# A change to a kernel

A Trainium2 kernel in raw Bass. Each change is traced through the code before it is run; then its result is given, and at the end why.

## The inputs

The reference program's inputs, by name, type and shape:

~~~text
x: float32 [16, 256, 256]
ctx_1024: float32 [16, 256, 256]
mask_BxS2_bk0: bool [16, 256]
mask_1x1xSxS2_ik0: int32 [1, 1, 256, 256]
g_xattn: float32 [4]
g_ffn: float32 [4]
L0_xattn_ln_x_g: float32 [256]
L0_xattn_ln_x_b: float32 [256]
L0_xattn_ln_l_g: float32 [256]
L0_xattn_ln_l_b: float32 [256]
L0_xattn_Wq: float32 [256, 1024]
L0_xattn_Wkv: float32 [256, 2048]
L0_xattn_Wout: float32 [1024, 256]
L0_xattn_ln_o_g: float32 [256]
L0_xattn_ln_o_b: float32 [256]
L0_ffn_Wq: float32 [256, 256]
L0_ffn_bq: float32 [256]
L0_ffn_Wk: float32 [256, 256]
L0_ffn_bk: float32 [256]
L0_ffn_Wv: float32 [256, 256]
L0_ffn_bv: float32 [256]
L0_ffn_Wp: float32 [256, 256]
L0_ffn_bp: float32 [256]
L0_ffn_Wr: float32 [15, 256]
L0_ffn_br: float32 [15]
L0_ffn_Ws: float32 [2, 256]
L0_ffn_bs: float32 [2]
L0_ffn_temperature: float32 [16, 1, 1]
L0_ffn_query_embedding: float32 [16, 1, 16]
L1_xattn_W_out: float32 [256, 256]
L1_xattn_b_out: float32 [256]
L1_ffn_gate_w: float32 [256, 32]
L1_ffn_shared_gate_w: float32 [256, 512]
L1_ffn_shared_up_w: float32 [256, 512]
L1_ffn_shared_down_w: float32 [512, 256]
L1_ffn_routed_gate_w: float32 [32, 256, 512]
L1_ffn_routed_up_w: float32 [32, 256, 512]
L1_ffn_routed_down_w: float32 [32, 512, 256]
L2_xattn_w_sim: float32 [768]
L2_xattn_b_sim: float32 [1]
L2_xattn_W_qv: float32 [1024, 256]
L2_xattn_b_qv: float32 [256]
L2_ffn_Win: float32 [256, 64]
L2_ffn_bin_: float32 [64]
L2_ffn_W1: float32 [64, 16]
L2_ffn_b1: float32 [64, 16]
L2_ffn_W2: float32 [64, 16]
L2_ffn_b2: float32 [64]
L2_ffn_Wout: float32 [64, 256]
L2_ffn_bout: float32 [256]
L3_xattn_w_out: float32 [256, 256]
L3_xattn_b_out: float32 [256]
L3_ffn_router_w: float32 [32, 256]
L3_ffn_router_bias: float32 [32]
L3_ffn_gate_w: float32 [32, 128, 256]
L3_ffn_up_w: float32 [32, 128, 256]
L3_ffn_down_w: float32 [32, 256, 128]
L3_ffn_sgate_w: float32 [512, 256]
L3_ffn_sup_w: float32 [512, 256]
L3_ffn_sdown_w: float32 [256, 512]
~~~

## The kernel

This version passes the check below. Parts that the changes do not touch are left out, as marked.

~~~python
from contextlib import ExitStack
import concourse.bass as bass
from concourse import mybir
P = 128
F32 = mybir.dt.float32
BF16 = mybir.dt.bfloat16
F16 = mybir.dt.float16
I32 = mybir.dt.int32
U32 = mybir.dt.uint32
U8 = mybir.dt.uint8
ALU = mybir.AluOpType
ACT = mybir.ActivationFunctionType
# ... lines 13 to 17 left out
EXPERTS = 32
# ... lines 19 to 21 left out
ACCS = 2
class Rotation:
# ... lines 24 to 27 left out
    def slot(self, name):
        return self.n[name] % self.slots
    def full(self, name):
        return self.full_sem[self.slot(name)]
    def taken(self, name):
        return self.taken_sem[self.slot(name)]
    def count(self, name):
        return self.n[name] // self.slots + 1
    def wait_room(self, pe, name):
        if self.count(name) > 1:
            pe.wait_ge(self.taken(name), self.count(name) - 1)
    def wait_full(self, eng, name):
        eng.wait_ge(self.full(name), self.count(name))
    def wait_taken(self, eng, name):
        eng.wait_ge(self.taken(name), self.count(name))
# ... lines 43 to 59 left out
def build(nc, a, out, B, stages):
    T = 2 * B
# ... lines 62 to 64 left out
    with top:
        def sb(ctx, name, shape, dt=F32):
            return ctx.enter_context(nc.sbuf_tensor(name, shape, dt))
# ... lines 68 to 72 left out
        ident = sb(top, "ident", [P, P])
# ... lines 74 to 77 left out
        ring = top.enter_context(nc.psum_tensor("ring", [P, RING, 1024], F32))
        acc = top.enter_context(nc.psum_tensor("acc", [P, ACCS, 512], F32))
        e_iota = sb(top, "e_iota", [P, EXPERTS])
        ones = sb(top, "ones", [P, P], BF16)
        earlier = sb(top, "earlier", [P, P], BF16)
# ... lines 83 to 88 left out
        def start_over(used):
            numbers = range(min(used), max(used) + 1)
            nc.gpsimd.dma_reset(numbers)
            nc.gpsimd.sem_clear(numbers)
# ... lines 93 to 132 left out
        def route_logits(dve, link, r, bank, bank_taken, count):
# ... lines 134 to 136 left out
            else:
                dve.tensor_tensor(r.logits[:], lg, r.bias[:].unsqueeze(1).to_broadcast([P, 2, EXPERTS]), ALU.add).then_inc(bank_taken, 1)
# ... lines 139 to 162 left out
        def route_count(pe, r, b, bank):
            for t in range(2):
                pe.matmul(bank[:, EXPERTS * t:EXPERTS * t + EXPERTS], earlier[:], r.pairs[:, t, :], start=True, stop=False, skip_group_check=True)
                ins = pe.matmul(bank[:, EXPERTS * t:EXPERTS * t + EXPERTS], ones[:], r.so_far[:, 2 * b + t, :], start=False, stop=True,
                                skip_group_check=True)
# ... lines 168 to 176 left out
        def on(b):
            return 0 <= b < B
# ... lines 179 to 185 left out
        if "A" in stages:
            with ExitStack() as ph:
# ... lines 188 to 239 left out
                places = [(B, p) for p in range(4, 40)] + [(B + 1, p) for p in range(24)]
                fill = {place: units[len(units) * n // len(places):len(units) * (n + 1) // len(places)] for n, place in enumerate(places)}
# ... lines 242 to 277 left out
                with Stage() as ctx:
# ... lines 279 to 323 left out
                    block = open_block(ctx)
# ... lines 325 to 353 left out
                    def _(sp):
# ... lines 355 to 413 left out
                    def _(pool):
# ... lines 415 to 422 left out
                        pool.memset(ident[:], 0.0).then_inc(made, 1)
# ... lines 424 to 433 left out
                        pool.iota(e_iota[:], [[1, EXPERTS]], base=0, channel_multiplier=0, allow_small_or_imprecise_dtypes=True).then_inc(made, 1)
# ... lines 435 to 460 left out
                    def _(pe):
# ... lines 462 to 809 left out
                    def _(act):
# ... lines 811 to 1001 left out
                    def _(dve):
# ... lines 1003 to 1307 left out
        def expert_layer(r, HW, gate, w_experts, first, early, finish):
# ... lines 1309 to 1316 left out
            with ExitStack() as ph:
# ... lines 1318 to 1333 left out
                if finish:
# ... lines 1335 to 1339 left out
                    block_row = s_("block_row", [P, 2 * P], I32)
# ... lines 1341 to 1344 left out
                if not finish:
# ... lines 1346 to 1353 left out
                WS = WN - D if finish else WN
                we = s_("we", [P, WB, WS])
                if finish:
# ... lines 1357 to 1362 left out
                if finish:
                    yk = s_("yk", [P, YB, K, D])
                    shares = s_("gated_shares", [P, K, T])
                ring_order = [("sgu", u, i) for u in range(first, early) for i in range(4)] + [("x", 0)]
                for u in range(NB):
                    ring_order += [("x", u + 1)] * (u + 1 < NB) + [("gu", u)]
                ring_order += [("sgu", u, i) for u in range(early, G) for i in range(4)] * finish
                acc_order = [("total",), ("inverse",)] + [("dn", t) for t in range(4 * first, 4 * early)] + [("y", u) for u in range(6)] + [("places",)] * finish
                acc_order += [("y", u) for u in range(6, NB)]
                acc_order += [("dn", t) for t in range(4 * early, T)] * finish
                with Stage() as ctx:
# ... lines 1374 to 1385 left out
                    if finish:
# ... lines 1387 to 1397 left out
                    block = open_block(ctx)
                    @block.sync
                    def _(sp):
                        if finish:
                            sp.dma_start(wd[:], w_experts[0:E, :, WS:WN].rearrange("e p n -> p e n")).then_inc(downs_loaded, 16)
                        if finish:
# ... lines 1404 to 1413 stand in the diff
                                  .then_inc(loaded[u % XB], 16)
                                if u >= WB:
                                    rg.wait_full(sp, ("gu", u - WB))
                                sp.dma_start(we[:, u % WB, :], w_experts[bass.ds(n // T, 1), :, 0:WS].rearrange("o p n -> (o p) n")).then_inc(weighted[u % WB], 16)
                            for i in range(XB):
# ... lines 1419 to 1430 left out
                        else:
                            sp.wait_ge(experts_ready, 1)
                            for u in range(NB):
                                e = sp.value_load(block_expert[u % P:u % P + 1, u // P:u // P + 1], min_val=0, max_val=E - 1)
# ... lines 1435 to 1437 left out
                            for u in range(first + 2, G):
# ... lines 1439 to 1442 left out
                    @block.gpsimd
                    def _(pool):
                        pool.iota(starts[:], [[P * P, 2]], base=0, channel_multiplier=P, allow_small_or_imprecise_dtypes=True).then_inc(consts, 1)
                        pool.memset(scan_ones[:], 1.0).then_inc(consts, 1)
                        if not finish:
# ... lines 1448 to 1450 left out
                        else:
# ... lines 1452 to 1463 left out
                            ac.wait_taken(pool, ("places",))
# ... lines 1465 to 1468 left out
                        if not finish:
# ... lines 1470 to 1475 left out
                    @block.tensor
                    def _(pe):
                        name = ("total",)
                        pe.matmul(acc[:, ac.slot(name), 0:E], ones[:], r.so_far[:, T, :], start=True, stop=True).then_inc(ac.full(name), 1)
                        def find_tokens(c):
                            name = ("inverse",)
                            pe.wait_ge(pairs_made, c + 1)
                            for i in range(PAIR):
                                n = PAIR * c + i
                                ins = pe.matmul(acc[:, ac.slot(name), 0:NB], by_place[:, c % 2, i, :], by_block[:, c % 2, i, :],
                                                start=(n == 0), stop=(n == PAIR * chunks - 1), skip_group_check=True)
                            ins.then_inc(pairs_used if c < chunks - 1 else ac.full(name), 1)
                        def shared_in(u, i):
                            name = ("sgu", u, i)
                            rg.wait_room(pe, name)
                            for j in range(2):
                                for c in range(C):
                                    ins = pe.matmul(ring[:, rg.slot(name), 512 * j:512 * j + 512],
                                                    ws[:, 1024 * j + 512 * c + P * i:1024 * j + 512 * c + P * i + P],
                                                    xt[u % 2][:, c, :], start=(c == 0), stop=(c == C - 1))
# ... lines 1496 to 1505 stand in the diff
                            ins.then_inc(ac.full(name), 1)
                        if finish:
                            for i in range(2):
                                shared_in(first, i)
# ... lines 1510 to 1512 left out
                            for c in range(2):
                                ins = pe.matmul(acc[:, ac.slot(name), P * c:P * c + P], ones32[:], spread[:, c, :], start=True, stop=True,
                                                skip_group_check=True)
                            ins.then_inc(ac.full(name), 1)
                            for i in range(2, 4):
                                shared_in(first, i)
                        else:
                            for n in range(8):
                                shared_in(first + n // 4, n % 4)
                                for c in range(chunks * n // 8, chunks * (n + 1) // 8):
                                    find_tokens(c)
                            for u in range(first + 2, early + 2):
# ... lines 1525 to 1528 left out
                        def rows(u):
                            pe.wait_ge(loaded[u % XB], 16 * (u // XB + 1))
                            rg.wait_room(pe, ("x", u))
                            for c in range(C):
                                ins = pe.transpose(ring[:, rg.slot(("x", u)), c * P:(c + 1) * P], xg[:, u % XB, c * P:(c + 1) * P], ident[:])
                            ins.then_inc(rg.full(("x", u)), 1)
                        def gate_up(u):
# ... lines 1536 to 1538 left out
                            for j in range(2):
                                for i in range(I):
                                    for c in range(C):
                                        w0 = C * HW * j + HW * c + P * i
                                        ins = pe.matmul(ring[:, rg.slot(("gu", u)), UP * j + P * i:UP * j + P * i + P], we[:, u % WB, w0:w0 + P],
                                                        xgt[:, u % 2, c, :], start=(c == 0), stop=(c == C - 1), skip_group_check=True)
                            ins.then_inc(rg.full(("gu", u)), 1)
                        def down(u):
                            if finish:
                                e = pe.value_load(block_expert[u % P:u % P + 1, u // P:u // P + 1], min_val=0, max_val=E - 1)
                            rg.wait_taken(pe, ("gu", u))
                            ac.wait_room(pe, ("y", u))
                            for i in range(I):
                                w0 = 2 * C * HW + D * i
                                w = wd[:, bass.ds(e, 1), :].rearrange("p o n -> p (o n)") if finish else we[:, u % WB, w0:w0 + D]
                                ins = pe.matmul(acc[:, ac.slot(("y", u)), 0:D], hid[:, u % 2, P * i:P * i + P], w,
                                                start=(i == 0), stop=(i == I - 1))
                            ins.then_inc(ac.full(("y", u)), 1)
                        if finish:
                            for i in range(4):
                                shared_out(4 * first + i)
# ... lines 1560 to 1562 left out
                        for u in range(NB):
# ... lines 1564 to 1568 left out
                            if finish and u == 6:
                                pe.wait_ge(places_cast, 1)
                                ac.wait_room(pe, ("places",))
                                for c in range(2):
                                    ins = pe.transpose(acc[:, ac.slot(("places",)), P * c:P * c + P], place_f[:, c, :], ident[:])
                                ins.then_inc(ac.full(("places",)), 1)
                        down(NB - 1)
                        if finish:
                            for u in range(early, G):
                                if u >= first + 2:
                                    pe.wait_ge(xt_loaded[u % 2], 16 * ((u - first - 2) // 2 + 1))
# ... lines 1580 to 1586 left out
                    def _(act):
                        def shared_silu(n):
# ... lines 1589 to 1592 left out
                            act.activation(shared_sil[:, n % 2, :], ring[:, rg.slot(name), 0:512], ACT.Silu).then_inc(shared_silued, 1)
# ... lines 1594 to 1598 left out
                        def put_rows(u):
# ... lines 1600 to 1602 left out
                            act.activation(yb[:, u % XB, :], acc[:, ac.slot(("y", u)), 0:D], ACT.Copy).then_inc(ac.taken(("y", u)), 1)
# ... lines 1604 to 1606 left out
                        for u in range(NB):
# ... lines 1608 to 1610 left out
                            act.activation(sil[:, u % 2, :], ring[:, rg.slot(("gu", u)), 0:HW], ACT.Silu).then_inc(silued, 1)
# ... lines 1612 to 1620 left out
                    def _(dve):
                        link = chain(dve, linked)
                        def starts_of_experts():
                            name = ("total",)
                            ac.wait_full(dve, name)
                            dve.wait_ge(consts, 3 if finish else 5)
                            dve.tensor_scalar(padded[:, 0, :], acc[:, ac.slot(name), 0:E], float(P - 1), None, ALU.add).then_inc(ac.taken(name), 1)
# ... lines 1628 to 1633 left out
                        def places():
                            dve.tensor_copy(count16[:], count[:])
                            dve.scalar_tensor_tensor(out=token[:], in0=token[:], scalar=0.0, in1=token[:], op0=ALU.is_ge, op1=ALU.add)
                            for k in range(K):
                                link(dve.tensor_tensor(looked[:], r.chosen[:, k, :, :], padded[:, 2, :].unsqueeze(1).to_broadcast([P, T, E]), ALU.mult))
                                link(dve.tensor_reduce(slotf[:, k, :], looked[:], AX.X, ALU.add))
                            link(dve.tensor_tensor(r.slots[:], slotf[:], r.rank[:], ALU.add))
                            dve.tensor_scalar(slot_parts[:, 0, :, :], r.slots[:].bitcast(I32), P - 1, None, ALU.bitwise_and)
                            link(dve.tensor_scalar(slot_parts[:, 1, :, :], r.slots[:].bitcast(I32), 7, None, ALU.arith_shift_right))
                            link(dve.tensor_copy(partf[:], slot_parts[:]))
                        def experts_of_blocks():
# ... lines 1645 to 1650 left out
                            if finish:
# ... lines 1652 to 1655 left out
                                dve.tensor_scalar(block_u32[:], block_n[:], float((EXPERTS + 1) * T - 1), None, ALU.min).then_inc(numbered, 1)
# ... lines 1657 to 1677 left out
                        def shared_hidden(n):
                            name = ("sgu", n // 4, n % 4)
                            dve.wait_ge(shared_silued, n - 4 * first + 1)
# ... lines 1681 to 1725 left out
                        for u in range(NB):
# ... lines 1727 to 1731 left out
                            if finish and u == 7:
                                ac.wait_full(dve, ("places",))
                                dve.tensor_copy(place[:], acc[:, ac.slot(("places",)), 0:2 * P]).then_inc(ac.taken(("places",)), 1)
# ... lines 1735 to 1761 left out
        def scatter_place(pool, b, t, k, scattered):
            pool.indirect_dma_start(out=cell_place, out_offset=bass.IndirectOffsetOnAxis(ap=rd.slots[:, k, 2 * b + t:2 * b + t + 1], axis=0),
                                    in_=rd.places[:, k, 2 * b + t:2 * b + t + 1], in_offset=None).then_inc(scattered, 16)
        if "C" in stages:
            with ExitStack() as ph:
# ... lines 1767 to 1799 left out
                neg_mask_t = sb(ph, "c_neg_mask_t", [P, 2, 256], BF16)
                ident_bf = sb(ph, "c_ident_bf", [P, P], BF16)
# ... lines 1802 to 1826 left out
                places = [(-4, 7)] * 7 + [(-3, q) for q in range(1, 8)] + [(-2, q) for q in range(1, 8)] + [(-1, q) for q in range(1, 5)]
                fill = {}
# ... lines 1829 to 1858 left out
                with Stage() as ctx:
# ... lines 1860 to 1903 left out
                    block = open_block(ctx)
# ... lines 1905 to 1920 left out
                    def xbank(name):
                        return ring[:, 2, 512 * xr.slot(name):512 * xr.slot(name) + 512]
# ... lines 1923 to 1927 left out
                    def _(sp):
# ... lines 1929 to 1978 left out
                    @block.gpsimd
                    def _(pool):
# ... lines 1981 to 1990 left out
                        pool.tensor_copy(ident_bf[:], ident[:]).then_inc(made, 1)
                        pool.iota(rd.places[:], [[1, rd.K], [rd.K * P, T]], base=0, channel_multiplier=rd.K).then_inc(places_made, 1)
                        pool.wait_ge(places_made, 1)
                        def places(b, n):
                            if 0 <= b < B - 1:
                                for t in range(2):
                                    scatter_place(pool, b, t, n, places_scattered)
                        def scatter(b, n):
                            if 0 <= b < B - 1:
                                pool.wait_ge(e_placed, b + 1)
                                for t in range(2):
                                    scatter_rows(pool, b, t, n, x_e[b % 3], e_scattered[b % 3])
                        for i in range(-4, B + 4):
                            if on(i + 2):
# ... lines 2005 to 2022 stand in the diff
                            pool.wait_ge(e_scattered[j], 16 * 2 * rd.K * ((B - 2 - j) // 3 + 1))
                    @block.tensor
                    def _(pe):
                        def shared(i, q):
                            for name in filled(i, q):
                                if name[0] == "dn":
# ... lines 2029 to 2035 left out
                                    for n in range(4):
                                        ins = pe.matmul(vbank[:, 256 * (t % 2):256 * (t % 2) + 256], hidden[:, m % 2, n, P * (t % 4):P * (t % 4) + P],
                                                        ws[:, 2048 + D * n:2048 + D * n + D], start=(n == 0), stop=(n == 3), skip_group_check=True)
                                    if t % 2 == 1:
                                        ins.then_inc(vr.full(full), 1)
                                else:
# ... lines 2042 to 2045 left out
                                    for c in range(C):
                                        w0 = 1024 * j + 512 * c + P * n
                                        ins = pe.matmul(gslot(full)[:, 512 * j:512 * j + 512], ws[:, w0:w0 + P], xt[m % 2][:, c, :],
                                                        start=(c == 0), stop=(c == C - 1), skip_group_check=True)
                                    if j == 1:
                                        ins.then_inc(gr.full(full), 1)
                        def late(i, q):
                            for name in late_fill.get((i, q), []):
                                xr.wait_room(pe, name)
                                if name[0] == "zd":
# ... lines 2056 to 2058 left out
                                    for n in range(4):
                                        ins = pe.matmul(xbank(name)[:, 0:256], late_hidden[g % 2][:, n, P * t:P * t + P],
                                                        ws[:, 2048 + D * n:2048 + D * n + D], start=(n == 0), stop=(n == 3), skip_group_check=True)
                                else:
# ... lines 2063 to 2067 left out
                                    for c in range(C):
                                        ins = pe.matmul(xbank(name), ws[:, w0 + 512 * c + P * n:w0 + 512 * c + P * n + P], xt[g % 2][:, c, :],
                                                        start=(c == 0), stop=(c == C - 1), skip_group_check=True)
                                ins.then_inc(xr.full(name), 1)
                        def turn_mask():
                            pe.wait_ge(masked, 1)
                            gr.wait_room(pe, ("mask",))
                            for k in range(2):
                                for t in range(2):
                                    ins = pe.transpose(gslot(("mask",))[:, 256 * k + P * t:256 * k + P * t + P], neg_mask[:, t, k * P:(k + 1) * P], ident[:])
                            ins.then_inc(gr.full(("mask",)), 1)
                        def x_turn(b):
                            pe.wait_ge(x_normed, b + 1)
                            xr.wait_room(pe, ("cN", b))
                            for c in range(C):
                                for t in range(2):
                                    ins = pe.transpose(xbank(("cN", b))[:, 256 * c + P * t:256 * c + P * t + P], normed[:, t, c * P:(c + 1) * P], ident[:])
                            ins.then_inc(xr.full(("cN", b)), 1)
                        def x_row_sim(b):
                            xr.wait_taken(pe, ("cN", b))
                            xr.wait_room(pe, ("simc", b))
                            for t in range(2):
                                for c in range(C):
                                    ins = pe.matmul(xbank(("simc", b))[:, t:t + 1], feats[:, c, t * P:(t + 1) * P], sim_cols[:, 0, c:c + 1],
# ... lines 2092 to 2102 left out
                        def x_best(b):
                            xr.wait_taken(pe, ("simc", b))
                            xr.wait_room(pe, ("best", b))
                            for t in range(2):
                                ins = pe.matmul(xbank(("best", b))[:, P * t:P * t + P], cols[:, 4 + t:5 + t].to_broadcast([P, P]), ident[:], start=True, stop=True,
                                                skip_group_check=True)
# ... lines 2109 to 2116 left out
                        def x_hat(b):
# ... lines 2118 to 2120 left out
                            for c in range(C):
                                for k in range(2):
                                    ins = pe.matmul(xbank(("hq", b))[:, 256 * c:256 * c + 256], cb[b % 2][:, k, c * P:(c + 1) * P], attn_t[:, k, :],
                                                    start=(k == 0), stop=(k == 1), skip_group_check=True)
                            ins.then_inc(xr.full(("hq", b)), 1)
                        def x_columns(b):
                            pe.wait_ge(x_soft, b + 1)
                            xr.wait_room(pe, ("bcol", b))
                            for t in range(2):
                                ins = pe.matmul(xbank(("bcol", b))[:, t:t + 1], srow[:, 1, t * P:(t + 1) * P], ident[:, 0:1], start=True, stop=True,
                                                skip_group_check=True)
                            ins.then_inc(xr.full(("bcol", b)), 1)
                        def x_mean(b):
                            xr.wait_taken(pe, ("bcol", b))
                            xr.wait_room(pe, ("hbar", b))
                            for c in range(C):
                                for t in range(2):
                                    ins = pe.matmul(xbank(("hbar", b))[:, c:c + 1], normed[:, t, c * P:(c + 1) * P], cols[:, 8 + t:9 + t],
                                                    start=(t == 0), stop=(t == 1), skip_group_check=True)
                            ins.then_inc(xr.full(("hbar", b)), 1)
                        def x_project(b, t):
                            if t == 0:
                                pe.wait_ge(x_folded, b + 1)
                                xr.wait_room(pe, ("qv", b))
                            for j in range(6):
                                ins = pe.matmul(xbank(("qv", b))[:, 256 * t:256 * t + 256], feats[:, j, t * P:(t + 1) * P],
                                                w_fold[:, j, :] if j < C else wqv[:, j, :], start=(j == 0), stop=(j == 5), skip_group_check=True)
                            if t == 1:
                                ins.then_inc(xr.full(("qv", b)), 1)
                        def f_turn(b):
                            pe.wait_ge(f_ready, b + 1)
                            fr.wait_room(pe, ("gT", b))
                            for c in range(C):
                                for t in range(2):
                                    ins = pe.transpose(fbank[:, 256 * c + P * t:256 * c + P * t + P], f_normed[:, t, c * P:(c + 1) * P], ident[:])
# ... lines 2156 to 2161 left out
                        def f_out(b):
                            pe.wait_ge(f_hidden_ready, 4 * (b + 1))
                            fr.wait_room(pe, ("g", b))
                            for i in range(4):
                                for q in range(4):
                                    n, m = 4 * (q // 2) + i, 32 * (q % 2)
                                    ins = pe.matmul(fbank[32 * q:32 * q + 32, 0:256], bd2[:, n, m:m + 32], h_t[:, n, :],
                                                    start=(i == 0), stop=(i == 3), skip_group_check=True)
                            ins.then_inc(fr.full(("g", b)), 1)
                        def f_project(b):
                            fr.wait_taken(pe, ("g", b))
                            for t in range(2):
                                ins = pe.matmul(fbank[:, 256 * t:256 * t + 256], g_t[:, t * P:(t + 1) * P], wo2[:], start=True, stop=True,
                                                skip_group_check=True)
                            ins.then_inc(fr.full(("fo", b)), 1)
                        def turn_queries(bank, b):
                            for g in range(4):
                                for t in range(2):
                                    ins = pe.transpose(bank[:, 256 * g + P * t:256 * g + P * t + P],
                                                       q_pad[b % 2][:, t, 4 * g:4 * g + 4, :].rearrange("p h s -> p (h s)"), ident[:])
                            return ins
                        def n_queries_in(b):
                            pe.wait_ge(n_queries, b + 1)
                            sr.wait_room(pe, ("Q", b))
                            turn_queries(sbank, b).then_inc(sr.full(("Q", b)), 1)
                        def n_queries_again(b):
# ... lines 2188 to 2193 stand in the diff
                                    pe.wait_ge(keys_loaded[qb % 3], 16 * (qb // 3 + 1))
                                    sr.wait_taken(pe, ("Q", qb))
                                sr.wait_room(pe, ("S", qb, s))
                            if tb is not None:
# ... lines 2198 to 2200 left out
                                for j in range(2):
                                    pe.matmul(tbank[:, 512 * j:512 * j + 512], ident_bf[:], neg_mask_t[:].rearrange("p k n -> p (k n)"),
                                              start=True, stop=False, skip_group_check=True)
                            for m in range(2):
                                for j in range(2):
                                    n = 512 * j + 256 * m
                                    if tb is not None:
                                        g, r = i // 2, 2 * (i % 2) + j
                                        ins = pe.matmul(tbank[:, n:n + 256], k_t[tb % 3][SLOT * r:SLOT * r + SLOT, g, m * P:(m + 1) * P],
                                                        q_t[SLOT * r:SLOT * r + SLOT, g, :], start=False, stop=True, skip_group_check=True)
                                        if m == 1 and j == 1:
                                            ins.then_inc(tr.full(("T", tb, i)), 1)
                                for j in range(2):
                                    n = 512 * j + 256 * m
                                    if qb is not None:
                                        g, r = s // 2, 2 * (s % 2) + j
                                        ins = pe.matmul(sbank[:, n:n + 256], q_s[SLOT * r:SLOT * r + SLOT, g, m * P:(m + 1) * P],
                                                        k_t[qb % 3][SLOT * r:SLOT * r + SLOT, g, :], start=True, stop=True, skip_group_check=True)
                                        if m == 1 and j == 1:
                                            ins.then_inc(sr.full(("S", qb, s)), 1)
                        def n_values_out(b, g):
# ... lines 2222 to 2228 left out
                            for k in range(2):
                                for r in range(4):
                                    ins = pe.matmul(vbank[SLOT * r:SLOT * r + SLOT, 256 * (g % 2):256 * (g % 2) + 256],
                                                    v_pad[b % 2][:, k, 4 * g + r, :], probs[:, (2 * g + r // 2) % 4, r % 2, k, :],
                                                    start=(k == 0), stop=(k == 1), skip_group_check=True)
# ... lines 2234 to 2237 left out
                        def n_turn_out(b):
                            tr.wait_room(pe, ("O", b))
                            vr.wait_taken(pe, ("av", b, 1))
                            for g in range(4):
                                for t in range(2):
                                    ins = pe.transpose(tbank[:, 512 * t + P * g:512 * t + P * g + P], o_t[:, g, t * P:(t + 1) * P], ident[:])
                            ins.then_inc(tr.full(("O", b)), 1)
                        def n_turn_heads(b):
                            tr.wait_taken(pe, ("O", b))
                            vr.wait_room(pe, ("HT", b))
                            for c in range(C):
                                for t in range(2):
                                    ins = pe.transpose(vbank[:, 256 * c + P * t:256 * c + P * t + P], heads[:, t, c * P:(c + 1) * P], ident[:])
                            ins.then_inc(vr.full(("HT", b)), 1)
                        def n_project(b):
                            vr.wait_taken(pe, ("HT", b))
                            for t in range(2):
                                for c in range(C):
                                    ins = pe.matmul(vbank[:, 256 * t:256 * t + 256], heads_t[:, c, t * P:(t + 1) * P], w3[:, c, :],
                                                    start=(c == 0), stop=(c == C - 1), skip_group_check=True)
                            ins.then_inc(vr.full(("cp", b)), 1)
                        def e_turn(b):
                            pe.wait_ge(e_ready, b + 1)
                            vr.wait_room(pe, ("eT", b))
                            for c in range(C):
                                for t in range(2):
                                    ins = pe.transpose(vbank[:, 256 * c + P * t:256 * c + P * t + P], x_e[b % 3][:, t, c * P:(c + 1) * P], ident[:])
                            ins.then_inc(vr.full(("eT", b)), 1)
                        def e_logits(b):
                            vr.wait_taken(pe, ("eT", b))
                            fr.wait_room(pe, ("lg", b))
                            for t in range(2):
                                for c in range(C):
                                    ins = pe.matmul(fbank[:, EXPERTS * t:EXPERTS * t + EXPERTS], e_t[:, c, t * P:(t + 1) * P], rd.weights[:, c, :],
                                                    start=(c == 0), stop=(c == C - 1), skip_group_check=True)
# ... lines 2273 to 2277 left out
                        for i in range(-4, B + 4):
# ... lines 2279 to 2293 left out
                                n_values_out(done, 3)
                            if on(sn):
                                n_queries_in(sn)
                            if on(tn):
# ... lines 2298 to 2303 stand in the diff
                                n_scores(sn, 0, None, None)
                            if on(x1):
# ... lines 2306 to 2313 stand in the diff
                            late(i, 1)
                            if on(x1):
                                x_row_sim(x1)
                            if on(f2):
                                f_project(f2)
                            if on(sn) or on(tn):
                                n_scores(sn if on(sn) else None, 2, tn if on(tn) else None, 1)
                            if on(e2):
                                e_count(e2)
                            if on(x1):
# ... lines 2324 to 2329 stand in the diff
                                n_scores(sn if on(sn) else None, 3, tn if on(tn) else None, 2)
                            if on(x1):
                                x_best(x1)
                            shared(i, 3)
                            late(i, 3)
# ... lines 2335 to 2359 left out
                            if on(x1):
                                x_mean(x1)
                            shared(i, 6)
                            late(i, 6)
                            if on(sn) or on(tn):
# ... lines 2365 to 2376 stand in the diff
                            vr.wait_full(act, ("eT", b))
                            if b >= 1:
                                act.wait_ge(e_turned_stored, 16 * b)
                            act.activation(e_t[:].rearrange("p c n -> p (c n)"), vbank, ACT.Copy).then_inc(vr.taken(("eT", b)), 1)
                        def e_exps(b):
                            act.wait_ge(e_topped, 2 * b + 2)
                            for t in range(2):
                                act.activation(rd.exps[:, t, 8:8 + EXPERTS], rd.logits[:, t, :], ACT.Exp, bias=rd.sums[:, 0, t:t + 1],
# ... lines 2385 to 2389 left out
                        def x_turn(b):
                            xr.wait_full(act, ("cN", b))
                            act.activation(feats[:, 0:2, :], halves(xbank(("cN", b))), ACT.Copy).then_inc(xr.taken(("cN", b)), 1)
                        def x_exps(b):
                            act.wait_ge(x_max, b + 1)
                            for t in range(2):
                                ins = act.activation(attn[:, t, :], xbank(("sim", b))[:, 256 * t:256 * t + 256], ACT.Exp,
                                                     bias=cols[:, t:t + 1], accum_out=cols[:, 2 + t:3 + t])
                            ins.then_inc(xr.taken(("sim", b)), 1)
                        def x_best(b):
                            act.wait_ge(x_best_max, b + 1)
                            act.activation(srow[:, 0, :], xbank(("best", b))[:, 0:256], ACT.Exp, bias=sums[:, 0:1],
                                           accum_out=sums[:, 1:2]).then_inc(xr.taken(("best", b)), 1)
                        def x_weights(b):
                            xr.wait_full(act, ("AT", b))
                            act.activation(attn_t[:], halves(xbank(("AT", b))), ACT.Copy).then_inc(xr.taken(("AT", b)), 1)
                        def x_hat(b):
                            xr.wait_full(act, ("hq", b))
                            act.activation(feats[:, 2:4, :], halves(xbank(("hq", b))), ACT.Copy).then_inc(xr.taken(("hq", b)), 1)
                        def x_columns(b):
                            xr.wait_full(act, ("bcol", b))
                            act.activation(cols[:, 8:10], xbank(("bcol", b))[:, 0:2], ACT.Copy).then_inc(xr.taken(("bcol", b)), 1)
# ... lines 2412 to 2453 left out
                        def late_turn(i, q):
                            for name in late_fill.get((i, q), []):
                                if name[0] == "zg":
# ... lines 2457 to 2460 left out
                                    act.activation(late_tanh[n % 4], xbank(name), ACT.Tanh, scale=0.5).then_inc(z_turned, 1)
# ... lines 2462 to 2537 left out
                    def _(dve):
# ... lines 2539 to 2584 left out
                        def x_best(b):
                            xr.wait_full(dve, ("best", b))
                            dve.tensor_reduce(sums[:, 0:1], xbank(("best", b))[:, 0:256], AX.X, ALU.max, negate=True).then_inc(x_best_max, 1)
# ... lines 2588 to 2594 left out
                        def x_fold(b):
                            xr.wait_full(dve, ("hbar", b))
                            dve.tensor_copy(cols[:, 10:12], xbank(("hbar", b))[:, 0:2]).then_inc(xr.taken(("hbar", b)), 1)
                            xr.wait_taken(dve, ("hbar", b))
# ... lines 2599 to 2602 left out
                        def x_add(b):
                            xr.wait_full(dve, ("qv", b))
                            add_out(b, xbank(("qv", b)), gates[:, 2:3], xr.taken(("qv", b)))
                            xr.wait_taken(dve, ("qv", b))
# ... lines 2607 to 2717 left out
                        def mask_turned():
                            gr.wait_full(dve, ("mask",))
                            dve.tensor_copy(neg_mask_t[:].rearrange("p k n -> p (k n)"), gslot(("mask",))[:, 0:512]).then_inc(gr.taken(("mask",)), 1)
# ... lines 2721 to 2872 left out
def kernel(**inputs):
# ... lines 2874 to 2877 left out
    B = arrays["x"].shape[0]
# ... lines 2879 to 2884 left out
~~~

## The check

Each version is built for the chip and then run in the instruction-level simulator with its race detector on. The run must end, and the outputs must be finite and agree with the reference within bounds. A version can fail by a data race, a semaphore race, a deadlock, NaN or inf, wrong values, a read of memory that it has not written, or a refusal by the build. The simulator fills memory that was never written with NaN and refuses most reads of bytes that still belong to an earlier tile.

## Change 1, to the kernel above

~~~diff
--- before.py
+++ after.py
@@ -1404,10 +1404,11 @@
                             ac.wait_taken(sp, ("inverse",))
                             sp.wait_ge(scattered, 16 * 2 * K)
                             for u in range(NB):
-                                if u % 4 == 0:
-                                    _, numbers = nc.values_load_multi_w_load_instructions(block_row[0:1, u:u + 4], engines=(mybir.EngineType.SP,),
-                                                                                          min_val=0, max_val=(EXPERTS + 1) * T - 1)
-                                n = numbers[u % 4]
+                                if u % 8 == 0:
+                                    _, numbers = nc.values_load_multi_w_load_instructions(block_row[0:1, u:u + 8], engines=(mybir.EngineType.SP,),
+                                                                                          min_val=0, max_val=(EXPERTS + 1) * T - 1,
+                                                                                          skip_runtime_bounds_check_because="block numbers are clipped on VectorE")
+                                n = numbers[u % 8]
                                 if u >= XB:
                                     rg.wait_full(sp, ("x", u - XB))
                                 sp.dma_start(xg[:, u % XB, :], cells.rearrange("(n p) d -> n p d", p=P)[bass.ds(n, 1), :, :].rearrange("o p d -> (o p) d"))\
@@ -1496,10 +1497,13 @@
                             ins.then_inc(rg.full(name), 1)
                         def shared_out(t):
                             u, name = t // 4, ("dn", t)
+                            ac.wait_room(pe, name)
+                            if finish and t == 4 * first:
+                                for _ in range(40):
+                                    pe.matmul(acc[:, ac.slot(name), 0:P], ident[:], ident[:], start=True, stop=True, skip_group_check=True)
                             if t % 4 == 0:
                                 for i in range(4):
                                     rg.wait_taken(pe, ("sgu", u, i))
-                            ac.wait_room(pe, name)
                             for i in range(4):
                                 ins = pe.matmul(acc[:, ac.slot(name), 0:D], hidden[:, u % 2, i, (t % 4) * P:(t % 4 + 1) * P],
                                                 ws[:, 2048 + D * i:2048 + D * i + D], start=(i == 0), stop=(i == 3))
@@ -2005,18 +2009,17 @@
                                 root(f_norm, f_asked, f_given, i + 2)
                             if on(i + 1):
                                 root(n_norm, n_asked, n_given, i + 1)
-                            for n in range(2):
-                                scatter(i - 4, n)
-                            places(i - 4, 0)
                             if on(i - 2):
                                 root(rd.norm, e_asked, e_given, i - 2)
+                            scatter(i - 4, 0)
+                            scatter(i - 4, 1)
                             if on(i + 5):
                                 gather(i + 5)
                             if on(i + 4):
                                 root(x_norm, x_asked, x_given, i + 4)
-                            for n in range(2, 4):
-                                scatter(i - 4, n)
-                            for n in range(1, 4):
+                            scatter(i - 4, 2)
+                            scatter(i - 4, 3)
+                            for n in range(4):
                                 places(i - 4, n)
                         pool.wait_ge(places_scattered, 16 * 2 * rd.K * (B - 1))
                         for j in range(3):
@@ -2188,6 +2191,13 @@
                             sr.wait_taken(pe, ("S", b, 7))
                             tr.wait_room(pe, ("Q2", b))
                             turn_queries(tbank, b).then_inc(tr.full(("Q2", b)), 1)
+                        def fill(i, n):
+                            if i >= B - 2:
+                                xr.wait_taken(pe, ("hbar", B - 1))
+                                xr.wait_taken(pe, ("qv", B - 1))
+                                for _ in range(n):
+                                    pe.matmul(xbank(("qv", B - 1)), ident_bf[:], neg_mask_t[:].rearrange("p k n -> p (k n)"),
+                                              start=True, stop=True, skip_group_check=True)
                         def n_scores(qb, s, tb, i):
                             if qb is not None:
                                 if s == 0:
@@ -2298,6 +2308,7 @@
                                 n_queries_again(tn)
                             if on(x2):
                                 x_project(x2, 1)
+                            fill(i, 4)
                             if on(done):
                                 n_turn_out(done)
                             if on(sn):
@@ -2306,8 +2317,10 @@
                                 x_turn(x1)
                             if on(f2):
                                 f_out(f2)
+                            fill(i, 6)
                             if on(sn) or on(tn):
                                 n_scores(sn if on(sn) else None, 1, tn if on(tn) else None, 0)
+                            fill(i, 4 * (not on(tn)))
                             if on(done):
                                 n_turn_heads(done)
                             shared(i, 1)
@@ -2324,6 +2337,7 @@
                                 x_sim(x1)
                             shared(i, 2)
                             late(i, 2)
+                            fill(i, 6)
                             if on(done):
                                 n_project(done)
                             if on(sn) or on(tn):
@@ -2365,12 +2379,14 @@
                                 n_scores(sn if on(sn) else None, 7, tn if on(tn) else None, 6)
                             if on(tn):
                                 n_values_out(tn, 2)
+                            fill(i, 6 * (not on(tn)))
                             if on(e1):
                                 e_logits(e1)
                             if on(tn):
                                 n_scores(None, None, tn, 7)
                             shared(i, 7)
                             late(i, 7)
+                        fill(B, 30)
                     @block.scalar
                     def _(act):
                         def e_turn(b):
~~~

### Trace

1. The hunks in diff order.
 - Expert layer, SP: block numbers are loaded eight at a time from `block_row[0:1, u:u + 8]` instead of four, with a reason string for skipping bounds checks.
 - Expert layer, PE: `shared_out` calls `ac.wait_room` first, then 40 matmuls of `ident` by `ident` go into `acc[:, slot, 0:P]` when `finish and t == 4 * first`, then the `sgu` waits follow.
 - Stage C, Pool: the scatters of `i - 4` move behind `root(rd.norm, ..., i - 2)`, and `places(i - 4, 0)` moves to the end.
 - Stage C, PE: a new `fill(i, n)` writes all 512 columns of `xbank(("qv", B - 1))` from `ident_bf` and `neg_mask_t`.
 - Calls to `fill` come after `x_project`, after `f_out`, after `n_scores(.., 1, ..)`, after `late(i, 2)`, after `n_values_out(tn, 2)`, and once after the loop.

2. Block numbers. For u = 0 the load reads columns 0..7, for u = 8 columns 8..15, and `numbers[u % 8]` picks the right one: u = 11 takes index 3 of the load made at 8. `block_row` is `[P, 2 * P]`, 256 columns. If NB is not a multiple of 8, the last load reads up to seven columns past NB. The PE spreads two chunks of P columns with `ones32`, so 256 columns are produced in PSUM; the copy to `block_row` is left out. The printed clip, `dve.tensor_scalar(block_u32[:], block_n[:], float((EXPERTS + 1) * T - 1), None, ALU.min)`, is of `block_u32`, not of `block_row`; its bound matches `max_val`, and the reason string says that block numbers are clipped on VectorE. If the left-out copy to `block_row` clips too, dropping the runtime check leaves the DMA index bounded above. Eight live SP registers replace four, and nothing printed gives a tight limit.

3. `shared_out` order. Could waiting for the acc slot before the `sgu` slots deadlock? PE needed both conditions before its first matmul in either order, and it issues nothing between them except the dummy matmuls, which increment no semaphore. The set of conditions for later work is the same.

4. The dummy matmuls in acc. `acc_order` is total (slot 0), inverse (slot 1), then `("dn", 4 * first)` in slot 0 with count 2. `wait_room` waits for taken ≥ 1, which is DVE's `.then_inc(ac.taken(name), 1)` on reading total. The dummies write only after that read. The real group begins with `start=(i == 0)` over 0:D and overwrites them. PE matmuls complete in program order, so `ac.full` from the last real matmul covers all. `ident` is fp32 `[P, P]` on both sides with an output of 128 columns, inside one bank. This hunk holds.

5. Pool order. Can `root(rd.norm, i - 2)` wait for something that only the later `scatter(i - 4, n)` supplies? `x_e[b % 3]` gives batch i-2 the buffer of batch i-5. The scatter of i-5 was issued one Pool iteration earlier, so its `e_scattered` does not depend on the moved lines. For i = 4: root(2) uses buffer 2, scatter(0) reads buffer 0; the writer of buffer 2 has no predecessor. For i = B + 1: root(B-1), scatter(B-3), still distinct buffers. The closing count `16 * 2 * rd.K * ((B - 2 - j) // 3 + 1)` counts the same scatters. `places` still issues all n = 0..3 per batch, so `16 * 2 * rd.K * (B - 1)` holds. No cycle appears.

6. Names and operands of `fill`. The outer `fill = {}` is shadowed only inside the PE function; `shared` goes through `filled(i, q)` and `late` through `late_fill`, both other names. `ident_bf` and the flattened `neg_mask_t` are both bf16, with 128 stationary and 512 moving columns. The output is 512 fp32, one bank of 2 KiB. `n_scores` uses the same operand pair into `tbank`, after its own waits, and the batches before B-3 have gone through it. Reading them is legal.

7. What orders `fill` against x work? At i = B-2 it waits `xr.wait_taken(pe, ("hbar", B - 1))` and `xr.wait_taken(pe, ("qv", B - 1))`. Pool's `root(x_norm, ..., i + 4)` runs ahead, so x1 and x2 plausibly reach B-1 by i = B-3; the definitions are left out. DVE's `add_out(..., xr.taken(("qv", b)))` gives that increment after reading. So the first fill comes after every x reader of that bank.

8. Who else uses the bank? `late(i, q)` calls `xr.wait_room(pe, name)` and writes `xbank(name)`, where `xbank` is `ring[:, 2, 512 * xr.slot(name):...]`. Ring entry 2 has 1024 columns, so there are two slots. Names after `("qv", B - 1)` alternate: the first late name takes the other slot, the second takes qv's own slot, the fourth again. `fill` waits only on the old count of qv. Once a second late name has been written, that wait is already met and says nothing about that name's reader.

9. Follow one such name. PE finishes a `zg` in qv's slot and signals `ins.then_inc(xr.full(name), 1)`. ACT later runs `act.activation(late_tanh[n % 4], xbank(name), ACT.Tanh, scale=0.5)`. PE, meanwhile, leaves `late(i, 2)` and goes directly to `fill(i, 6)`, whose matmuls write the same 512 columns with `start=True`. Between them stand only the two stale waits. Is there another line that makes PE wait for that late name's taken? Only the next late name on that slot does, through its own `wait_room`, and that comes after the fill. `n_project` and `n_scores` wait on vr, tr and sr, which are other rotations.

10. The schedule in `late_fill` is left out. Late names share xr's two banks with nine or so x names per batch, and the tail, where x has ended, is where those banks are free; `fill` starts in that same tail at i = B-2. `fill(B, 30)` after the last `late(i, 7)` has the same exposure: if the final or next-to-last late name lies in qv's slot, nothing makes PE wait for its read. With two slots, any two consecutive late names include one in that slot.

11. The consequence is a PE write against an ACT or VectorE read in one bank and the same quadrants. The Trainium skill's PSUM page states that the hardware does not arbitrate such a pair, raises a collision and mostly gives the reader wrong data, so a semaphore guard per bank is needed. Overwritten `zg` or `zd` results would also be wrong values, but the unordered access is met first.

12. Weighing. The load width, the acc dummies and the Pool move hold on the printed lines. The one access without an ordering line is `fill`'s write to `xbank(("qv", B - 1))` after late names have reused that slot. The remaining uncertainty is the unseen `late_fill`, which could end before i = B-2. The forecast is a data race on that PSUM bank.

Verdict before the run: it fails with a data race (chance of passing: 30 in 100).

### Result

The version failed with a data race.

~~~text
PsumBankConflict: PSUM bank conflict (core 0): DVE READ(ring) and the earlier PE WRITE(ring) both use PSUM bank 5, partitions 0-31, and nothing orders them: the earlier instruction is PE instruction #15115 and engine DVE is only synchronized with PE instructions through #15087.
Prior Instruction I-36058 :  PE Matmult out=[dt.float32@ring_set+2560:[[3072, 128], [1, 512]]] in=[dt.bfloat16@c_neg_mask_t_set:[[512, 128], [1, 512]], dt.bfloat16@c_ident_bf_set:[[128, 128], [1, 128]]] start_tensor_calc=True stop_tensor_calc=True tile_size=(128, 128) tile_position=(0, 0) 
Current Instruction I-40798 : DVE TensorScalarPtr wait:S[c_x_full1]>=77 out=[dt.float32@c_x_pool_set:[[2048, 128], [1, 512]]] in=[dt.float32@c_x_pool_set:[[2048, 128], [1, 512]], 0.5, dt.float32@ring_set+2560:[[3072, 128], [1, 512]]] op0=AluOpType.mult reverse0=False op1=AluOpType.mult reverse1=False apply_transpose=False is_tensor_scalar_addr=False is_scalar_tensor_tensor=True is_tensor_tensor_scan=False negate_second_output=False  update:S[c_x_taken1]++1
~~~

## Trying a fix

Step 9 found this, with step 8's slot reuse; the reader differs. PE #15115 is `fill` writing ring+2560, xr slot 1. DVE, waiting on c_x_full1>=77, knows PE only through #15087. A bank without later owners is needed: sbank after ("S", B - 1, 7).

~~~diff
--- before.py
+++ after.py
@@ -2193,9 +2193,8 @@
                             turn_queries(tbank, b).then_inc(tr.full(("Q2", b)), 1)
                         def fill(i, n):
-                            if i >= B - 2:
-                                xr.wait_taken(pe, ("hbar", B - 1))
-                                xr.wait_taken(pe, ("qv", B - 1))
+                            if i >= B - 2 and tn >= B - 1:
+                                sr.wait_taken(pe, ("S", B - 1, 7))
                                 for _ in range(n):
-                                    pe.matmul(xbank(("qv", B - 1)), ident_bf[:], neg_mask_t[:].rearrange("p k n -> p (k n)"),
+                                    pe.matmul(sbank[:, 0:512], ident_bf[:], neg_mask_t[:].rearrange("p k n -> p (k n)"),
                                               start=True, stop=True, skip_group_check=True)
                         def n_scores(qb, s, tb, i):
~~~

`n_queries_again(B - 1)` already waits for ("S", B - 1, 7) to be taken before any enabled fill, so the repeated wait should add no deadlock, and the late names keep both x banks to themselves. No printed sr name follows. The fills while tn is below B - 1 fall away. The risks are left-out lines: the definition of tn, and whether gslot or another user shares sbank in the tail; the printed places of shared work are all negative. Chance of passing: 85 in 100.

The patched version passed the check.

The run confirms that fills into `sbank` leave no unordered access that the check sees; the patched version was not run on a chip. The patch cures the fault but gives up the fills while `tn` is below `B - 1`. "A bank without later owners is needed" is too strong: a wait for the slot's latest reader would also order the access. The value of `tn` and the tail's users of `sbank` were guessed, since those lines are left out.

## Why change 1 failed

The rule comes from `wait_room`: a slot may be rewritten only after the `taken` of its previous name, and `count` moves with each name. Before the change, every printed PE write to an x bank belonged to a name of the rotation, and every such name whose opening lines are printed is guarded in this way. `fill` had no name of its own, and its fixed counts stayed met after reuse.

A chip could be harmed too. Nothing keeps the fill from overwriting a result still to be read, and the PSUM page of the Trainium skill says that a simultaneous PE write and VectorE read in one bank and quadrant raises an error and mostly gives the reader wrong data.

The trace in hindsight. The forecast was right, by the real cause. Steps 8 and 9 decided it, and they hold. Step 9 followed a `zg` read by ACT as its example; the reported reader is DVE, which step 11 allowed.

Steps 7, 8 and 10 rested on the left-out order of the xr names and on the left-out `late_fill`. The result settles that some name in that slot was still unread at a fill; whether it was a late name is likely, not shown. The wider number load, the dummies in `acc` and the moved Pool scatters, which steps 2, 4 and 5 closed, stand in the patched version too, though no run tested them alone.

To carry over. When dummy matmuls are added into a PSUM slot of a rotation, check that each burst is ordered after the last read of the slot's latest name, as a wait for that name's `taken` orders it. A wait for one fixed earlier name stays met after the slot is reused.
